# Product order in the feed-forward hidden layers on the tensor engine, and the order of the last vector-engine steps of each trip

A Trainium2 kernel in raw Bass, reviewed for correctness before it was run.

## The reference

~~~python
import numpy as np
import jax
import jax.numpy as jnp
def _softmax(x, axis=-1):
    return jax.nn.softmax(x, axis=axis)
def _gelu(x):
    return jax.nn.gelu(x, approximate=True)
def _silu(x):
    return jax.nn.silu(x)
def _sigmoid(x):
    return jax.nn.sigmoid(x)
def _layernorm(x, axis=-1, eps=1e-05):
    m = jnp.mean(x, axis=axis, keepdims=True)
    v = jnp.var(x, axis=axis, keepdims=True)
    return (x - m) / jnp.sqrt(v + eps)
def _scatter_add(tgt, idx, src, axis=0):
    return tgt.at[idx].add(src)
def _segment_sum(src, seg, n):
    return jax.ops.segment_sum(src, seg, n)
kernel_name = 'mk_sandwich_d1_jaxref_r8_e66c07'
def setup_inputs(seed: int=0):
    np.random.seed(seed)
    _w = jnp.asarray
    def _L0_attn_setup():
        import math
        import jax, jax.numpy as jnp
        import numpy as np
        DIM = 128
        HID = 256
        QK = 128
        G = 32
        B, N = (4, 512)
        NUM_BUCKETS = 32
        MAX_DIST = 128
        def _rel_pos_bias(rel_emb, g, scale):
            pos = jnp.arange(g)
            rel = pos[None, :] - pos[:, None]
            n = -rel
            nb = NUM_BUCKETS // 2
            ret = (n < 0).astype(jnp.int32) * nb
            n = jnp.abs(n)
            max_exact = nb // 2
            is_small = n < max_exact
            val_large = max_exact + (jnp.log(jnp.maximum(n, 1).astype(jnp.float32) / max_exact) / math.log(MAX_DIST / max_exact) * (nb - max_exact)).astype(jnp.int32)
            val_large = jnp.minimum(val_large, nb - 1)
            bucket = ret + jnp.where(is_small, n, val_large)
            return rel_emb[bucket, 0] * scale
        def _layernorm(x, g, b, eps=1e-05):
            mu = jnp.mean(x, axis=-1, keepdims=True)
            var = jnp.mean((x - mu) ** 2, axis=-1, keepdims=True)
            return (x - mu) * jax.lax.rsqrt(var + eps) * g + b
        key = jax.random.key(seed)
        ks = jax.random.split(key, 8)
        return {'x': jax.random.normal(ks[0], (B, N, DIM), dtype=jnp.float32), 'ln_g': jnp.ones((DIM,), jnp.float32), 'ln_b': jnp.zeros((DIM,), jnp.float32), 'W_h': jax.random.normal(ks[1], (DIM, 2 * HID), jnp.float32) * 0.02, 'b_h': jnp.zeros((2 * HID,), jnp.float32), 'W_qk': jax.random.normal(ks[2], (DIM, QK), jnp.float32) * 0.02, 'b_qk': jnp.zeros((QK,), jnp.float32), 'os_gamma': jax.random.normal(ks[3], (4, QK), jnp.float32) * 0.02, 'os_beta': jnp.zeros((4, QK), jnp.float32), 'rel_emb': jax.random.normal(ks[4], (NUM_BUCKETS, 1), jnp.float32) * 0.02, 'W_out': jax.random.normal(ks[5], (HID, DIM), jnp.float32) * 0.02, 'b_out': jnp.zeros((DIM,), jnp.float32)}
    _L0_attn_in = _L0_attn_setup()
    def _L0_ffn_setup():
        import jax, jax.numpy as jnp
        import numpy as np
        D_IN, D_HID = (128, 512)
        def _ternary(key, shape):
            return jax.random.randint(key, shape, -1, 2).astype(jnp.float32)
        def _tlin(x, w, s):
            return jnp.einsum('bsi,oi->bso', x, w) * s
        key = jax.random.key(seed)
        ks = jax.random.split(key, 12)
        inv = lambda fan: 1.0 / np.sqrt(fan).astype(np.float32)
        return {'x': jax.random.normal(ks[0], (4, 256, D_IN), dtype=jnp.float32), 'w1_w': _ternary(ks[1], (D_HID, D_IN)), 'w1_s': jax.random.uniform(ks[2], (D_HID,), dtype=jnp.float32) * inv(D_IN), 'w2_w': _ternary(ks[3], (D_HID, D_IN)), 'w2_s': jax.random.uniform(ks[4], (D_HID,), dtype=jnp.float32) * inv(D_IN), 'h1_w': _ternary(ks[5], (D_HID, D_HID)), 'h1_s': jax.random.uniform(ks[6], (D_HID,), dtype=jnp.float32) * inv(D_HID), 'h2_w': _ternary(ks[7], (D_HID, D_HID)), 'h2_s': jax.random.uniform(ks[8], (D_HID,), dtype=jnp.float32) * inv(D_HID), 'w3_w': _ternary(ks[9], (D_IN, D_HID)), 'w3_s': jax.random.uniform(ks[10], (D_IN,), dtype=jnp.float32) * inv(D_HID)}
    _L0_ffn_in = _L0_ffn_setup()
    _d = {'L0_attn_x': _L0_attn_in['x'], 'L0_attn_ln_g': _L0_attn_in['ln_g'], 'L0_attn_ln_b': _L0_attn_in['ln_b'], 'L0_attn_W_h': _L0_attn_in['W_h'], 'L0_attn_b_h': _L0_attn_in['b_h'], 'L0_attn_W_qk': _L0_attn_in['W_qk'], 'L0_attn_b_qk': _L0_attn_in['b_qk'], 'L0_attn_os_gamma': _L0_attn_in['os_gamma'], 'L0_attn_os_beta': _L0_attn_in['os_beta'], 'L0_attn_rel_emb': _L0_attn_in['rel_emb'], 'L0_attn_W_out': _L0_attn_in['W_out'], 'L0_attn_b_out': _L0_attn_in['b_out'], 'L0_ffn_w1_w': _L0_ffn_in['w1_w'], 'L0_ffn_w1_s': _L0_ffn_in['w1_s'], 'L0_ffn_w2_w': _L0_ffn_in['w2_w'], 'L0_ffn_w2_s': _L0_ffn_in['w2_s'], 'L0_ffn_h1_w': _L0_ffn_in['h1_w'], 'L0_ffn_h1_s': _L0_ffn_in['h1_s'], 'L0_ffn_h2_w': _L0_ffn_in['h2_w'], 'L0_ffn_h2_s': _L0_ffn_in['h2_s'], 'L0_ffn_w3_w': _L0_ffn_in['w3_w'], 'L0_ffn_w3_s': _L0_ffn_in['w3_s']}
    _x0 = _d['L0_attn_x']
    _d['L0_attn_x'] = jax.random.normal(jax.random.fold_in(jax.random.key(seed), 1), (16, 256, 128), dtype=_x0.dtype)
    del _x0
    return _d
def reference(L0_attn_x, L0_attn_ln_g, L0_attn_ln_b, L0_attn_W_h, L0_attn_b_h, L0_attn_W_qk, L0_attn_b_qk, L0_attn_os_gamma, L0_attn_os_beta, L0_attn_rel_emb, L0_attn_W_out, L0_attn_b_out, L0_ffn_w1_w, L0_ffn_w1_s, L0_ffn_w2_w, L0_ffn_w2_s, L0_ffn_h1_w, L0_ffn_h1_s, L0_ffn_h2_w, L0_ffn_h2_s, L0_ffn_w3_w, L0_ffn_w3_s):
    def _L0_attn_ref(x, ln_g, ln_b, W_h, b_h, W_qk, b_qk, os_gamma, os_beta, rel_emb, W_out, b_out):
        import math
        import jax, jax.numpy as jnp
        import numpy as np
        DIM = 128
        HID = 256
        QK = 128
        G = 32
        B, N = (4, 512)
        NUM_BUCKETS = 32
        MAX_DIST = 128
        def _rel_pos_bias(rel_emb, g, scale):
            pos = jnp.arange(g)
            rel = pos[None, :] - pos[:, None]
            n = -rel
            nb = NUM_BUCKETS // 2
            ret = (n < 0).astype(jnp.int32) * nb
            n = jnp.abs(n)
            max_exact = nb // 2
            is_small = n < max_exact
            val_large = max_exact + (jnp.log(jnp.maximum(n, 1).astype(jnp.float32) / max_exact) / math.log(MAX_DIST / max_exact) * (nb - max_exact)).astype(jnp.int32)
            val_large = jnp.minimum(val_large, nb - 1)
            bucket = ret + jnp.where(is_small, n, val_large)
            return rel_emb[bucket, 0] * scale
        def _layernorm(x, g, b, eps=1e-05):
            mu = jnp.mean(x, axis=-1, keepdims=True)
            var = jnp.mean((x - mu) ** 2, axis=-1, keepdims=True)
            return (x - mu) * jax.lax.rsqrt(var + eps) * g + b
        b, n = (x.shape[0], x.shape[1])
        ng = n // G
        normed = _layernorm(x, ln_g, ln_b)
        hid = jax.nn.silu(normed @ W_h + b_h)
        v, gate = (hid[..., :HID], hid[..., HID:])
        qk = jax.nn.silu(normed @ W_qk + b_qk)
        heads = qk[..., None, :] * os_gamma + os_beta
        quad_q, lin_q, quad_k, lin_k = [heads[..., h, :] for h in range(4)]
        def grp(t):
            return t.reshape(b, ng, G, t.shape[-1])
        quad_q, quad_k, lin_q, lin_k, vg = map(grp, (quad_q, quad_k, lin_q, lin_k, v))
        sim = jnp.einsum('bgid,bgjd->bgij', quad_q, quad_k) / G
        sim = sim + _rel_pos_bias(rel_emb, G, QK ** 0.5)
        attn = jax.nn.relu(sim) ** 2
        quad_out = jnp.einsum('bgij,bgje->bgie', attn, vg)
        lin_kv = jnp.einsum('bgnd,bgne->bde', lin_k, vg) / n
        lin_out = jnp.einsum('bde,bgnd->bgne', lin_kv, lin_q)
        out = (quad_out + lin_out).reshape(b, n, HID)
        out = gate * out
        return out @ W_out + b_out + x
    def _L0_ffn_ref(x, w1_w, w1_s, w2_w, w2_s, h1_w, h1_s, h2_w, h2_s, w3_w, w3_s):
        import jax, jax.numpy as jnp
        import numpy as np
        D_IN, D_HID = (128, 512)
        def _ternary(key, shape):
            return jax.random.randint(key, shape, -1, 2).astype(jnp.float32)
        def _tlin(x, w, s):
            return jnp.einsum('bsi,oi->bso', x, w) * s
        h = jax.nn.silu(_tlin(x, w1_w, w1_s)) * _tlin(x, w2_w, w2_s)
        h = jax.nn.gelu(_tlin(h, h1_w, h1_s), approximate=False)
        h = jax.nn.gelu(_tlin(h, h2_w, h2_s), approximate=False)
        return _tlin(h, w3_w, w3_s)
    x = L0_attn_x
    x = x + _layernorm(_L0_attn_ref(_layernorm(x, axis=-1), L0_attn_ln_g, L0_attn_ln_b, L0_attn_W_h, L0_attn_b_h, L0_attn_W_qk, L0_attn_b_qk, L0_attn_os_gamma, L0_attn_os_beta, L0_attn_rel_emb, L0_attn_W_out, L0_attn_b_out), axis=-1)
    x = x + _layernorm(_L0_ffn_ref(_layernorm(x, axis=-1), L0_ffn_w1_w, L0_ffn_w1_s, L0_ffn_w2_w, L0_ffn_w2_s, L0_ffn_h1_w, L0_ffn_h1_s, L0_ffn_h2_w, L0_ffn_h2_s, L0_ffn_w3_w, L0_ffn_w3_s), axis=-1)
    return x
_drawn_inputs = setup_inputs
def setup_inputs(seed=0):
    import zlib
    import numpy as np
    out = dict(_drawn_inputs(seed))
    spreads = {'L0_attn_ln_g': (1.0, 0.6),
     'L0_attn_ln_b': (0.0, 0.8),
     'L0_attn_b_h': (0.0, 0.8),
     'L0_attn_b_qk': (0.0, 2.0),
     'L0_attn_os_beta': (0.0, 0.8),
     'L0_attn_b_out': (0.0, 0.8)}
    factors = {'L0_attn_W_h': 8.0,
     'L0_attn_W_qk': 8.0,
     'L0_attn_os_gamma': 8.0,
     'L0_attn_rel_emb': 8.0,
     'L0_attn_W_out': 8.0}
    for name, (base, spread) in spreads.items():
        noise = np.random.default_rng([zlib.crc32(name.encode()), seed]).standard_normal(out[name].shape)
        drawn = base * np.exp(spread * noise) if base else spread * noise
        out[name] = jnp.asarray(drawn.astype(out[name].dtype))
    for name, factor in factors.items():
        out[name] = (out[name] * factor).astype(out[name].dtype)
    return out
~~~

## The kernel before

This version passed the check below.

Parts that the change does not touch are left out, as marked.

~~~python
from contextlib import ExitStack
import numpy as np
import concourse.bass as bass
from concourse import mybir
P = 128
DIM = 128
HID = 256
FFN = 512
TOKENS = 4096
ROW = 256
GROUP = 32
CHUNK = 512
CHUNKS = TOKENS // CHUNK
TILES = CHUNK // P
ROWS = CHUNK // ROW
KF = FFN // P
KH = HID // P
BUCKETS = 32
MAX_DIST = 128
EPS = 1e-5
WARM_UP = 10
MASKED = -1e38
W1, W2, H1, H2, W3 = 0, FFN, 2 * FFN, 2 * FFN + KF * FFN, 2 * FFN + 2 * KF * FFN
FFN_COLS = W3 + KF * DIM
FFN_PIECES = [(W1, H1), (H1, H2), (H2, FFN_COLS)]
WV, WG, WQK, WOUT = 0, HID, 2 * HID, 2 * HID + DIM
ATT_COLS = WOUT + KH * DIM
C_LNG, C_LNB, C_BG, C_BQK, C_GAMMA, C_BETA = 0, 1, 2, 4, 5, 9
C_S1, C_S2, C_SH1, C_SH2, C_S3 = 13, 17, 21, 25, 29
VEC_COLS = 30
QUAD_Q, LIN_Q, QUAD_K, LIN_K = range(4)
WHOLE = (slice(0, CHUNK), range(TILES), 0)
HALVES = [(CHUNKS - 1 + h, (slice(h * ROW, (h + 1) * ROW), range(2 * h, 2 * h + 2), 4 - 4 * h))
# ... lines 34 to 37 left out
ALU = mybir.AluOpType
ACT = mybir.ActivationFunctionType
AX_X = mybir.AxisListType.X
def build(nc, x, att_w, ffn_w, vectors, bias_v, b_out, rel_emb, one_hot, own_keys, identity, out):
    ctx = ExitStack()
    with ctx:
        def sb(name, shape, dt=F32):
            return ctx.enter_context(nc.sbuf_tensor(name, shape, dt))
        def sem(name):
            return ctx.enter_context(nc.semaphore(name))
# ... lines 48 to 62 left out
        BR = GROUP + 1
# ... lines 64 to 113 left out
        NORMS = ("x0", "x", "att", "x1", "ffn")
# ... lines 115 to 118 left out
        bank = [ctx.enter_context(nc.psum_tensor(f"bank{b}", [P, CHUNK], F32)) for b in range(8)]
        B_LAST, B_V, B_TURN1, B_KV, B_GATE, B_SIM, B_TURN, B_TOK = 0, (1, 2), 3, 5, (4, 5), 4, 6, 7
        B_REL, B_BIAS = (3, 0), 2
        B_LAST_Z, B_Z = 3, 1
# ... lines 123 to 165 left out
        def follows_another(i):
            return not (isinstance(i, int) and i == 0)
        def x_norm_of(i):
            return ("x", i - 1, x_in) if follows_another(i) else ("x0", 0, x_res)
        def turn1_bank(i):
            return B_TURN if isinstance(i, int) and i == CHUNKS - 1 else B_TURN1
        block = ctx.enter_context(nc.Block())
        @block.sync
        def _(sp):
            def load_x(i):
                if follows_another(i) and not (isinstance(i, int) and i == 1):
                    sp.wait_ge(x_hat_set, i)
                    sp.wait_ge(x_normed, i)
# ... lines 179 to 197 left out
            load_x(2)
            with sp.Fori(1, CHUNKS - 2) as i:
                load_residual(i)
                load_x(i + 2)
                store(i - 1)
            load_residual(CHUNKS - 2)
            store(CHUNKS - 3)
            load_residual(CHUNKS - 1)
            store(CHUNKS - 2)
            for f, (s, tiles, b) in HALVES:
                sp.wait_ge(out_ready, f + 1)
                sp.dma_start(out_chunks[CHUNKS - 1][:, tiles[0]:tiles[-1] + 1, :],
                             y_out[:, tiles[0]:tiles[-1] + 1, :]).then_inc(out_free, 16)
            sp.wait_ge(out_free, 16 * (CHUNKS + 2))
        @block.tensor
        def _(pe):
            def turn_x_hat(i):
                pe.wait_ge(x_hat_set, i + 1)
                for t in range(TILES):
                    last = pe.transpose(bank[B_TURN][:, cols(t)], x_hat[:, t, :], ident[:, :])
                last.then_inc(xt_ps, 1)
            def project_qk(i, after_projection=True):
                pe.wait_ge(xt_hi_set, i + 1)
                pe.wait_ge(xt_lo_set, i + 1)
                if after_projection and follows_another(i):
                    pe.wait_ge(y_att_set, i)
                ps = bank[B_TOK][:, :]
                w = slice(WQK, WQK + DIM)
                pe.matmul(ps, att_hi[:, w], xt_hi[:, :], start=True, stop=False)
                pe.matmul(ps, att_hi[:, w], xt_lo[:, :], start=False, stop=False)
                pe.matmul(ps, att_lo[:, w], xt_hi[:, :], start=False, stop=True).then_inc(qk_ps, 1)
            def project_v(i, tiles=range(TILES)):
                w = slice(WV, WV + HID)
                for t in tiles:
                    ps = bank[B_V[t // 2]][:, (t % 2) * HID:(t % 2 + 1) * HID]
                    pe.matmul(ps, xt_hi[:, cols(t)], att_hi[:, w], start=True, stop=False)
                    pe.matmul(ps, xt_lo[:, cols(t)], att_hi[:, w], start=False, stop=False)
                    pe.matmul(ps, xt_hi[:, cols(t)], att_lo[:, w], start=False, stop=False)
                    last = pe.matmul(ps, ones_r[:, :], bias_rows[:, :], start=False, stop=True)
                    if t % 2:
                        last.then_inc(v_ps, 1)
            def project_gate(i):
                for k in range(KH):
                    ps = bank[B_GATE[k]][:, :]
                    w = slice(WG + k * P, WG + (k + 1) * P)
                    pe.matmul(ps, att_hi[:, w], xt_hi[:, :], start=True, stop=False)
                    pe.matmul(ps, att_hi[:, w], xt_lo[:, :], start=False, stop=False)
                    pe.matmul(ps, att_lo[:, w], xt_hi[:, :], start=False, stop=True).then_inc(gate_ps, 1)
            def turn_keys(i):
                pe.wait_ge(lin_k_head, i + 1)
                for t in range(TILES):
                    last = pe.transpose(bank[B_TURN][:, cols(t)], head_t[:, LIN_K, cols(t)], ident[:, :])
                last.then_inc(lin_k_ps, 1)
            def similarities(i):
                pe.wait_ge(quad_heads, i + 1)
                pe.wait_ge(gate_set, KH * i + 1)
                for t in range(TILES):
                    last = pe.matmul(bank[B_SIM][:, cols(t)], head_t[:, QUAD_K, cols(t)],
                                     head_t[:, QUAD_Q, cols(t)], start=True, stop=True)
                last.then_inc(sim_ps, 1)
            def keys_values(i):
                pe.wait_ge(lin_k_set, i + 1)
                pe.wait_ge(v_set, 2 * i + 2)
                pe.wait_ge(gate_set, KH * i + KH)
                for r in range(ROWS):
                    for t in range(2):
                        last = pe.matmul(bank[B_KV][:, r * HID:(r + 1) * HID], lin_k[:, 2 * r + t, :],
                                         v_tok[:, 2 * r + t, :], start=(t == 0), stop=(t == 1))
                last.then_inc(kv_ps, 1)
            def mix(i):
                pe.wait_ge(attn_set, i + 1)
                for k in range(KH):
                    for t in range(TILES):
                        pe.matmul(bank[B_GATE[k]][:, cols(t)], v_tok[:, t, k * P:(k + 1) * P],
                                  attn[:, t, :], start=(t == 0), stop=False)
                    if k == 0:
                        pe.wait_ge(kv_set, i + 1)
                        pe.wait_ge(lin_q_head, i + 1)
                    for r in range(ROWS):
                        last = pe.matmul(bank[B_GATE[k]][:, r * ROW:(r + 1) * ROW],
                                         lin_kv[:, r, k * P:(k + 1) * P],
                                         head_t[:, LIN_Q, r * ROW:(r + 1) * ROW],
                                         start=False, stop=(r == ROWS - 1))
                    last.then_inc(mix_ps, 1)
            def project_out(i):
                pe.wait_ge(gated_set, KH * i + KH)
                for t in range(TILES):
                    for k in range(KH):
                        last = pe.matmul(bank[B_TOK][:, cols(t)], gated_t[:, k, cols(t)],
                                         att[:, WOUT + k * DIM:WOUT + (k + 1) * DIM],
                                         start=(k == 0), stop=(k == KH - 1))
                last.then_inc(proj_ps, 1)
            def turn_x1_hat(i):
                pe.wait_ge(x1_hat_set, i + 1)
                if isinstance(i, int) and i == CHUNKS - 1:
                    pe.wait_ge(lin_k_set, CHUNKS)
                for t in range(TILES):
                    last = pe.transpose(bank[turn1_bank(i)][:, cols(t)], x1_hat[:, t, :], ident[:, :])
                last.then_inc(x1t_ps, 1)
            def weigh(ps, at, hi, lo, start, stop, with_lo):
                w = slice(at, at + P)
                pe.matmul(ps, ffn_hi[:, w], hi, start=start, stop=False)
                if with_lo:
                    pe.matmul(ps, ffn_lo[:, w], hi, start=False, stop=False)
                return pe.matmul(ps, ffn_hi[:, w], lo, start=False, stop=stop)
            def gated_layer(f, with_lo, part=WHOLE, blocks=range(KF)):
                s, tiles, b0 = part
                for m in blocks:
                    for at, b, done in ((W1, 2 * m % 4, w1_ps), (W2, 2 * m % 4 + 1, w2_ps)):
                        if m >= 2 and at == W1:
                            pe.wait_ge(silu_set, KF * f + m - 1)
                        if m >= 2 and at == W2:
                            pe.wait_ge(h0_set, KF * f + m - 1)
                        weigh(bank[b0 + b][:, s], at + m * P, x1t_hi[:, s], x1t_lo[:, s], True, True,
                              with_lo).then_inc(done, 1)
            def hidden_layer(f, at, hi, lo, hi_set, lo_set, done, blocks, with_lo, part):
                s, tiles, b0 = part
                def product(m, k):
                    return weigh(bank[b0 + m][:, s], at + k * FFN + m * P, hi[:, k, s], lo[:, k, s],
                                 k == 0, k == KF - 1, with_lo)
                early = [m for m in blocks if m < KF - 1]
                for k in range(KF - 1):
                    pe.wait_ge(hi_set, KF * f + k + 1)
                    pe.wait_ge(lo_set, KF * f + k + 1)
                    product(early[0], k)
                for m in early[1:]:
                    for k in range(KF - 1):
                        product(m, k)
                pe.wait_ge(hi_set, KF * f + KF)
                pe.wait_ge(lo_set, KF * f + KF)
                for m in early:
                    product(m, KF - 1).then_inc(done, 1)
                if KF - 1 in blocks:
                    for k in range(KF):
                        last = product(KF - 1, k)
                    last.then_inc(done, 1)
            def first_hidden_layer(f, with_lo, part=WHOLE, blocks=range(KF)):
                pe.wait_ge(silu_set, KF * f + KF)
                pe.wait_ge(h0_set, KF * f + KF - 1)
                hidden_layer(f, H1, h0_hi, h0_lo, h0_hi_set, h0_lo_set, h1_ps, blocks, with_lo, part)
            def second_hidden_layer(f, with_lo, part=WHOLE):
                hidden_layer(f, H2, g1_hi, g1_lo, g1_hi_set, g1_lo_set, h2_ps, range(KF), with_lo, part)
            def last_layer(f, blocks, with_lo, part=WHOLE):
                s, tiles, b0 = part
                for k in blocks:
                    pe.wait_ge(g2_hi_set, KF * f + k + 1)
                    pe.wait_ge(g2_lo_set, KF * f + k + 1)
                    last = weigh(bank[b0 + B_LAST][:, s], W3 + k * DIM, g2_hi[:, k, s], g2_lo[:, k, s],
                                 k == 0, k == KF - 1, with_lo)
                if KF - 1 in blocks:
                    last.then_inc(w3_ps, 1)
            def turn_z(f, tiles, to_bank):
                pe.wait_ge(z_set, f + 1)
                for t in tiles:
                    last = pe.transpose(bank[to_bank][:, cols(t)], z_t[:, cols(t)], ident[:, :])
                last.then_inc(z_tok_ps, 1)
            pe.wait_ge(consts_set, 1)
            for n in range(WARM_UP):
                pe.matmul(bank[0][:, :], h0_hi[:, 0, 0:P], h0_hi[:, 0, :], start=True, stop=True)
            pe.wait_ge(att_in, 16)
            pe.wait_ge(lnb_set, 1)
            pe.matmul(bank[B_BIAS][0:BR, 0:HID], lnb_pair[:, :], att[:, WV:WV + HID],
                      start=True, stop=True).then_inc(bias_ps, 1)
            for k in range(KH + 1):
                last = pe.matmul(bank[B_BIAS][:, HID + k:HID + k + 1], att[:, WG + k * P:WG + (k + 1) * P],
                                 col(C_LNB), start=True, stop=True)
            last.then_inc(bias_ps, 1)
            pe.wait_ge(ident_in, 16)
            turn_x_hat(0)
            pe.wait_ge(rel_in, 48)
            pe.wait_ge(rel_wide_set, 1)
            for n in range(2):
                last = pe.matmul(bank[B_REL[n]][:, :], rel_wide[:, :], hot[:, n * CHUNK:(n + 1) * CHUNK],
                                 start=True, stop=True)
            last.then_inc(rel_ps, 1)
            pe.wait_ge(att_split, 1)
            project_qk(0)
            project_gate(0)
            pe.wait_ge(bias_split, 1)
            pe.wait_ge(gqk_set, 1)
            project_v(0)
            turn_x_hat(1)
            similarities(0)
            pe.wait_ge(xt_lo_set, 2)
            turn_keys(0)
            pe.wait_ge(qk_set, 1)
            project_qk(1, after_projection=False)
            keys_values(0)
            mix(0)
            pe.wait_ge(out_w_in, 16)
            pe.wait_ge(qk_set, 2)
            project_out(0)
            project_v(1)
            turn_keys(1)
            project_gate(1)
            similarities(1)
            keys_values(1)
            mix(1)
            turn_x1_hat(0)
            pe.wait_ge(lo_summed, len(FFN_PIECES))
            pe.matmul(bank[0][0:1, 0:len(FFN_PIECES)], ones[:, :], lo_sums[:, :],
                      start=True, stop=True).then_inc(lo_ps, 1)
            def steps(with_lo):
                def ffn_and_attention(i, ahead):
                    f = i - 1
                    pe.wait_ge(x1t_hi_set, f + 1)
                    pe.wait_ge(x1t_lo_set, f + 1)
                    gated_layer(f, with_lo)
                    project_out(i)
                    first_hidden_layer(f, with_lo)
                    if ahead:
                        turn_x_hat(i + 1)
                    second_hidden_layer(f, with_lo)
                    if ahead:
                        project_qk(i + 1)
                    last_layer(f, range(KF - 1), with_lo)
                    if ahead:
                        project_v(i + 1, range(TILES // 2))
                    else:
                        turn_x1_hat(i)
                    last_layer(f, [KF - 1], with_lo)
                    if ahead:
                        project_v(i + 1, range(TILES // 2, TILES))
                        pe.wait_ge(qk_set, i + 2)
                        turn_z(f, range(TILES), B_TOK)
                        turn_keys(i + 1)
                        project_gate(i + 1)
                        similarities(i + 1)
                        keys_values(i + 1)
                        turn_x1_hat(i)
                        mix(i + 1)
                with pe.Fori(1, CHUNKS - 1) as i:
                    ffn_and_attention(i, True)
                ffn_and_attention(CHUNKS - 1, False)
                (fa, a), (fb, b) = HALVES
                pe.wait_ge(x1t_hi_set, CHUNKS)
                pe.wait_ge(x1t_lo_set, CHUNKS)
                pe.wait_ge(y_att_set, CHUNKS)
                gated_layer(fa, with_lo, a, range(KF // 2))
                turn_z(CHUNKS - 2, range(TILES), B_LAST_Z)
                gated_layer(fa, with_lo, a, range(KF // 2, KF))
                gated_layer(fb, with_lo, b, range(1))
                first_hidden_layer(fa, with_lo, a, range(KF // 2))
                pe.wait_ge(z_hat_set, CHUNKS - 1)
                gated_layer(fb, with_lo, b, range(1, KF))
                first_hidden_layer(fa, with_lo, a, range(KF // 2, KF))
                first_hidden_layer(fb, with_lo, b)
                second_hidden_layer(fa, with_lo, a)
                second_hidden_layer(fb, with_lo, b)
                last_layer(fa, range(KF), with_lo, a)
                last_layer(fb, range(KF), with_lo, b)
                for f, (s, tiles, b0) in HALVES:
                    turn_z(f, tiles, b0 + B_Z)
            pe.wait_ge(lo_flag_set, 1)
            has_lo = pe.value_load(lo_flag[0:1, 0:1], min_val=0, max_val=1)
            with pe.If(has_lo):
# ... lines 454 to 457 left out
        def _(act):
# ... lines 459 to 490 left out
            def round_x1_hat(i):
                act.wait_ge(x1t_ps, i + 1)
                act.copy(x1t_hi[:, :], bank[turn1_bank(i)][:, :]).then_inc(x1t_hi_set, 1)
            def silu_w1(f, part=WHOLE):
                s, tiles, b0 = part
                for m in range(KF):
                    act.wait_ge(w1_ps, KF * f + m + 1)
                    act.activation(silu_t[:, m, s], bank[b0 + 2 * m % 4][:, s], ACT.Silu,
                                   scale=col(C_S1 + m)).then_inc(silu_set, 1)
            def gelus(f, ps_done, scale, hi, hi_set, part=WHOLE):
                s, tiles, b0 = part
                for m in range(KF):
# ... lines 503 to 505 left out
                    act.activation(hi[:, m, s], bank[b0 + m][:, s], ACT.Gelu,
                                   scale=col(scale + m)).then_inc(hi_set, 1)
            def scale_z(f, part=WHOLE):
                s, tiles, b0 = part
                act.wait_ge(w3_ps, f + 1)
# ... lines 511 to 542 left out
            sum_ffn_low(2)
            def step(i, ahead):
                silu_w1(i - 1)
                gelus(i - 1, h1_ps, C_SH1, g1_hi, g1_hi_set)
                if ahead:
                    round_x_hat(i + 1)
                gelus(i - 1, h2_ps, C_SH2, g2_hi, g2_hi_set)
                if ahead:
                    activations_qk(i + 1)
                    scale_z(i - 1)
# ... lines 553 to 570 left out
        def _(dve):
            def statistics(name, i, tile_of, tiles=range(TILES)):
# ... lines 573 to 579 left out
                last.then_inc(mv_done[name], 1)
            def normalize(name, to, tile_of, done, root=0, tiles=range(TILES)):
                for t in tiles:
                    last = dve.tensor_scalar(to[:, t, :], tile_of(t), mv[name][:, t, 0:1],
                                             rstd[name][:, root + t:root + t + 1],
                                             ALU.subtract, ALU.mult)
                last.then_inc(done, 1)
            def of(buffer):
                return lambda t: buffer[:, t, :]
            def of_bank(b):
                return lambda t: bank[b][:, cols(t)]
            def x_statistics(i):
                name, n, source = x_norm_of(i)
                if follows_another(i):
                    dve.wait_ge(x_loaded, 16 * i)
                else:
                    dve.wait_ge(res_loaded, 16)
                statistics(name, n, of(source))
# ... lines 598 to 610 left out
            def heads(i):
                dve.wait_ge(qk_set, i + 1)
                for h, done in ((LIN_K, lin_k_head), (QUAD_K, None), (QUAD_Q, quad_heads)):
                    last = dve.tensor_scalar(head_t[:, h, :], qk_t[:, :], col(C_GAMMA + h),
                                             col(C_BETA + h), ALU.mult, ALU.add)
                    if done is not None:
                        last.then_inc(done, 1)
            def attention(i):
                dve.wait_ge(sim_ps, i + 1)
# ... lines 620 to 652 left out
            def low_x1_hat(i):
                dve.wait_ge(x1t_hi_set, i + 1)
                dve.tensor_tensor(x1t_lo[:, :], bank[turn1_bank(i)][:, :], x1t_hi[:, :].bitcast(F32),
                                  ALU.subtract).then_inc(x1t_lo_set, 1)
            def gated_layer(f, part=WHOLE):
                s, tiles, b0 = part
                def product(m):
                    dve.wait_ge(silu_set, KF * f + m + 1)
                    dve.wait_ge(w2_ps, KF * f + m + 1)
                    dve.scalar_tensor_tensor(h0[:, m, s], bank[b0 + 2 * m % 4 + 1][:, s], col(C_S2 + m),
                                             silu_t[:, m, s], ALU.mult, ALU.mult).then_inc(h0_set, 1)
                def low(m):
                    dve.wait_ge(h0_hi_set, KF * f + m + 1)
                    dve.tensor_tensor(h0_lo[:, m, s], h0[:, m, s], h0_hi[:, m, s].bitcast(F32),
                                      ALU.subtract).then_inc(h0_lo_set, 1)
                product(0)
                for m in range(1, KF):
                    product(m)
                    low(m - 1)
                low(KF - 1)
            def low_gelu(f, m, hi, lo, hi_set, lo_set, part=WHOLE):
                s, tiles, b0 = part
                dve.wait_ge(hi_set, KF * f + m + 1)
                dve.tensor_tensor(lo[:, m, s], gelu_t[:, m, s], hi[:, m, s].bitcast(F32),
                                  ALU.subtract).then_inc(lo_set, 1)
            def z_statistics(f, b=B_TOK, tiles=range(TILES)):
                dve.wait_ge(z_tok_ps, f + 1)
                statistics("ffn", f, of_bank(b), tiles)
            def z_normalize(f, b=B_TOK, tiles=range(TILES)):
                dve.wait_ge(rstd_done["ffn"], f + 1)
                normalize("ffn", z_hat, of_bank(b), z_hat_set, tiles=tiles)
            dve.memset(h0_hi[:, 0, :].bitcast(F32), 1.0)
            dve.memset(minus_half[:, :], -0.5)
            dve.memset(ones[:, :], 1.0)
            dve.memset(ones_r[:, :].bitcast(F32), 1.0)
            dve.memset(lnb_pair[:, :], 0.0)
            dve.memset(rel_bias[:, :], MASKED)
            dve.memset(bias_raw[:, :], 0.0).then_inc(consts_set, 1)
            x_statistics(0)
            dve.wait_ge(consts_set, 1)
            dve.wait_ge(vec_in, 16)
            for c in (0, GROUP):
                last = dve.tensor_copy(lnb_pair[:, c:c + 1], col(C_LNB))
            last.then_inc(lnb_set, 1)
            dve.wait_ge(rel_in, 48)
            dve.tensor_scalar(rel_wide[:, :], rel[:, 0:1].broadcast_to([BUCKETS, P]), 1.0, None,
                              ALU.mult).then_inc(rel_wide_set, 1)
            dve.wait_ge(att_in, 16)
            dve.tensor_scalar(att_g, att[:, 0:WOUT], col(C_LNG), None, ALU.mult).then_inc(att_scaled, 1)
            x_statistics(1)
            x_normalize_twice(0)
            dve.wait_ge(att_rounded, 1)
            dve.tensor_tensor(att_lo[:, :], att_g, att_hi[:, :].bitcast(F32),
                              ALU.subtract).then_inc(att_split, 1)
            dve.wait_ge(bias_ps, 2)
            dve.wait_ge(bias_in, 32)
            dve.tensor_tensor(bias_gqk[:, :], bank[B_BIAS][:, HID:HID + KH + 1], col(C_BG, KH + 1), ALU.add).then_inc(gqk_set, 1)
            dve.tensor_tensor(bias_sum[:, :], bank[B_BIAS][0:BR, 0:HID], bias_raw[:, :], ALU.add).then_inc(bias_added, 1)
            low_x_hat(0)
            dve.wait_ge(bias_added, 1)
            dve.tensor_copy(bias_rnd[:, :], bias_sum[:, :])
            dve.tensor_copy(bias_rows[:, :], bias_sum[:, :]).then_inc(bias_added, 1)
            dve.wait_ge(bias_added, 2)
            dve.tensor_tensor(bias_rows[GROUP:BR, :], bias_sum[GROUP:BR, :],
                              bias_rnd[GROUP:BR, :].bitcast(F32), ALU.subtract).then_inc(bias_split, 1)
            x_normalize_twice(1)
            heads(0)
            x_normalize(0)
            dve.wait_ge(rel_ps, 1)
            half = GROUP // 2
            for n in range(2):
                last = dve.tensor_tensor(rel_picked[:, n * half:(n + 1) * half, :],
                                         bank[B_REL[n]][:, :].rearrange("p (q k) -> p q k", k=GROUP),
                                         own_key[:, :].unsqueeze(1).broadcast_to([P, half, GROUP]), ALU.mult)
            last.then_inc(rel_set, 1)
            dve.wait_ge(rel_set, 1)
            dve.reduce_sum(rel_group[:, :], rel_picked, AX_X).then_inc(rel_set, 1)
            dve.wait_ge(rel_set, 2)
            for g in range(P // GROUP):
                s = slice(g * GROUP, (g + 1) * GROUP)
                last = dve.tensor_scalar(rel_bias[s, s], rel_group[s, :], float(DIM) ** 0.5, None, ALU.mult)
            last.then_inc(rel_set, 1)
            low_x_hat(1)
            dve.wait_ge(rel_set, 3)
            attention(0)
            heads(1)
            x_normalize(1)
            gate_mix(0)
            add_x_norm(0)
            y_normalize(0)
            add_x(0)
            x1_statistics(0)
            attention(1)
            x1_normalize(0)
            low_x1_hat(0)
            dve.wait_ge(lo_ps, 1)
            dve.reduce_sum(lo_total[:, :], bank[0][0:1, 0:len(FFN_PIECES)], AX_X).then_inc(lo_total_set, 1)
            dve.wait_ge(lo_total_set, 1)
            dve.tensor_scalar(lo_flag[:, :], lo_total[:, :], 0.0, None, ALU.is_gt).then_inc(lo_flag_set, 1)
            def low_gelu1(f, m):
                low_gelu(f, m, g1_hi, g1_lo, g1_hi_set, g1_lo_set)
            def low_gelu2(f, m):
                low_gelu(f, m, g2_hi, g2_lo, g2_hi_set, g2_lo_set)
            def step(i, ahead):
                f = i - 1
                if ahead:
                    x_statistics(i + 1)
                gate_mix(i)
                gated_layer(f)
                add_x_norm(i)
                low_gelu1(f, 0)
                if ahead:
                    x_normalize_twice(i + 1)
                low_gelu1(f, 1)
                y_normalize(i)
                low_gelu1(f, 2)
                add_x(i)
                low_gelu1(f, 3)
                x1_statistics(i)
                if ahead:
                    low_x_hat(i + 1)
                    x_normalize(i + 1)
                low_gelu2(f, 0)
                low_gelu2(f, 1)
                x1_normalize(i)
                low_gelu2(f, 2)
                low_gelu2(f, 3)
                if ahead:
                    heads(i + 1)
                    z_statistics(f)
                    attention(i + 1)
                low_x1_hat(i)
                if ahead:
                    z_normalize(f)
            with dve.Fori(1, CHUNKS - 1) as i:
                step(i, True)
            step(CHUNKS - 1, False)
            (fa, a), (fb, b) = HALVES
            gated_layer(fa, a)
            z_statistics(CHUNKS - 2, B_LAST_Z)
            z_normalize(CHUNKS - 2, B_LAST_Z)
            gated_layer(fb, b)
            for hi, lo, hi_set, lo_set in ((g1_hi, g1_lo, g1_hi_set, g1_lo_set),
                                           (g2_hi, g2_lo, g2_hi_set, g2_lo_set)):
                for f, part in HALVES:
                    for m in range(KF):
                        low_gelu(f, m, hi, lo, hi_set, lo_set, part)
            for f, (s, tiles, b0) in HALVES:
                z_statistics(f, b0 + B_Z, tiles)
            for f, (s, tiles, b0) in HALVES:
                z_normalize(f, b0 + B_Z, tiles)
        @block.gpsimd
        def _(pool):
            def after(semaphore, value):
                pool.wait_ge(semaphore, value)
                pool.sem_inc(waits_passed, 1)
            def root(name, i, twice=False, tiles=range(TILES)):
                after(mv_done[name], i + 1)
                a, b = tiles[0], tiles[-1] + 1
                last = pool.tensor_scalar(arg[name][:, a:b], mv[name][:, a:b, 1], 1.0, EPS,
                                          ALU.mult, ALU.add)
                if twice:
                    last = pool.tensor_scalar(arg[name][:, TILES:2 * TILES], mv[name][:, :, 1], 1.0 + EPS,
                                              EPS * EPS, ALU.mult, ALU.add)
                    b = 2 * TILES
                last.then_inc(arg_done[name], 1)
                pool.wait_ge(arg_done[name], i + 1)
                pool.tensor_tensor(rstd[name][:, a:b], arg[name][:, a:b], minus_half[:, a:b],
                                   ALU.pow).then_inc(rstd_done[name], 1)
            def root_x(i):
                name, n, source = x_norm_of(i)
                root(name, n, twice=True)
            def add_b_out(i):
                pool.wait_ge(x_normed, i + 1)
                if follows_another(i):
                    pool.wait_ge(y_att_set, i)
                pool.tensor_tensor(x_norm_b[:, :, :], x_norm[:, :, :],
                                   bout[:, :].unsqueeze(1).broadcast_to([P, TILES, DIM]),
                                   ALU.add).then_inc(norm_b_set, 1)
            def lin_q(i):
                after(qk_set, i + 1)
                pool.tensor_scalar(head_t[:, LIN_Q, :], qk_t[:, :], col(C_GAMMA + LIN_Q),
                                   col(C_BETA + LIN_Q), ALU.mult, ALU.add).then_inc(lin_q_head, 1)
            def round_h0(f, part=WHOLE):
                s, tiles, b0 = part
                for m in range(KF):
                    after(h0_set, KF * f + m + 1)
                    pool.tensor_scalar(h0_hi[:, m, s], h0[:, m, s], 1.0, 0.0,
                                       ALU.mult, ALU.add).then_inc(h0_hi_set, 1)
            def keep_x1(f):
                if follows_another(f):
                    pool.wait_ge(out_ready, f)
                after(x1_set, f + 1)
                pool.tensor_scalar(flat(x1_res), flat(x1), 1.0, 0.0, ALU.mult, ALU.add).then_inc(x1_kept, 1)
            def make_out(f):
                pool.wait_ge(z_hat_set, f + 1)
                pool.wait_ge(out_free, 16 * f + 16)
                pool.tensor_tensor(flat(y_out), flat(z_hat), flat(x1_res), ALU.add).then_inc(out_ready, 1)
            pool.wait_ge(consts_set, 1)
            root_x(0)
            pool.wait_ge(vec_in, 16)
            pool.wait_ge(bout_in, 16)
            root_x(1)
            lin_q(0)
            add_b_out(0)
            def low_ffn(p):
                a, b = FFN_PIECES[p]
                pool.wait_ge(ffn_rounded, p + 1)
                pool.tensor_tensor(ffn_lo[:, a:b], ffn[:, a:b], ffn_hi[:, a:b].bitcast(F32),
                                   ALU.subtract).then_inc(ffn_split, 1)
            low_ffn(0)
            low_ffn(1)
            pool.wait_ge(mix_ps, KH)
            lin_q(1)
            root("att", 0)
            add_b_out(1)
            root("x1", 0)
            keep_x1(0)
            low_ffn(2)
            def step(i, ahead):
                if ahead:
                    root_x(i + 1)
                round_h0(i - 1)
                root("att", i)
                root("x1", i)
                if ahead:
                    add_b_out(i + 1)
                    lin_q(i + 1)
                    root("ffn", i - 1)
                    make_out(i - 1)
                    keep_x1(i)
            with pool.Fori(1, CHUNKS - 1) as i:
                step(i, True)
            step(CHUNKS - 1, False)
            (fa, a), (fb, b) = HALVES
            round_h0(fa, a)
            root("ffn", CHUNKS - 2)
            round_h0(fb, b)
            make_out(CHUNKS - 2)
            keep_x1(CHUNKS - 1)
            for f, (s, tiles, b0) in HALVES:
                root("ffn", f, tiles=tiles)
            for f, (s, tiles, b0) in HALVES:
                pool.wait_ge(z_hat_set, f + 1)
                pool.wait_ge(out_free, 16 * CHUNKS)
                a, b = tiles[0], tiles[-1] + 1
                pool.tensor_tensor(y_out[:, a:b, :], z_hat[:, a:b, :], x1_res[:, a:b, :],
                                   ALU.add).then_inc(out_ready, 1)
def _bucket_table():
    pos = np.arange(GROUP)
    n = -(pos[None, :] - pos[:, None])
    nb = BUCKETS // 2
    ret = (n < 0).astype(np.int32) * nb
    n = np.abs(n)
# ... lines 907 to 918 left out
def kernel(**inputs):
# ... lines 920 to 924 left out
    layout = {
# ... lines 926 to 936 left out
        "own_keys": np.tile(np.eye(GROUP, dtype=np.float32), (P // GROUP, 1)),
# ... lines 938 to 941 left out
    for name, v in layout.items():
        v = np.ascontiguousarray(v)
        arrays[f"in_{name}"] = v
        args.append(nc.dram_tensor(f"in_{name}", v.shape, F32, kind="ExternalInput").ap())
    out = nc.dram_tensor("out_x", (TOKENS, DIM), F32, kind="ExternalOutput").ap()
# ... lines 947 to 950 left out
~~~

## The change

The hidden layers now hold back the last product of only two output blocks (one in the half-chunk tail). The remaining blocks run start to finish, so their results leave PSUM at staggered times and the activations overlap the matmuls. On the vector engine the normalisation of the feed-forward output moves ahead of the low part of the transposed x1. That lets the pool engine form the output sooner.

~~~diff
--- before.py
+++ after.py
@@ -314,24 +314,26 @@
                 s, tiles, b0 = part
                 def product(m, k):
                     return weigh(bank[b0 + m][:, s], at + k * FFN + m * P, hi[:, k, s], lo[:, k, s],
                                  k == 0, k == KF - 1, with_lo)
-                early = [m for m in blocks if m < KF - 1]
-                for k in range(KF - 1):
-                    pe.wait_ge(hi_set, KF * f + k + 1)
-                    pe.wait_ge(lo_set, KF * f + k + 1)
-                    product(early[0], k)
-                for m in early[1:]:
+                early = [m for m in blocks if m < (2 if part is WHOLE else 1)]
+                if early:
                     for k in range(KF - 1):
-                        product(m, k)
-                pe.wait_ge(hi_set, KF * f + KF)
-                pe.wait_ge(lo_set, KF * f + KF)
-                for m in early:
-                    product(m, KF - 1).then_inc(done, 1)
-                if KF - 1 in blocks:
-                    for k in range(KF):
-                        last = product(KF - 1, k)
-                    last.then_inc(done, 1)
+                        pe.wait_ge(hi_set, KF * f + k + 1)
+                        pe.wait_ge(lo_set, KF * f + k + 1)
+                        product(early[0], k)
+                    for m in early[1:]:
+                        for k in range(KF - 1):
+                            product(m, k)
+                    pe.wait_ge(hi_set, KF * f + KF)
+                    pe.wait_ge(lo_set, KF * f + KF)
+                    for m in early:
+                        product(m, KF - 1).then_inc(done, 1)
+                for m in blocks:
+                    if m not in early:
+                        for k in range(KF):
+                            last = product(m, k)
+                        last.then_inc(done, 1)
             def first_hidden_layer(f, with_lo, part=WHOLE, blocks=range(KF)):
                 pe.wait_ge(silu_set, KF * f + KF)
                 pe.wait_ge(h0_set, KF * f + KF - 1)
                 hidden_layer(f, H1, h0_hi, h0_lo, h0_hi_set, h0_lo_set, h1_ps, blocks, with_lo, part)
@@ -780,11 +782,10 @@
                 if ahead:
                     heads(i + 1)
                     z_statistics(f)
                     attention(i + 1)
+                    z_normalize(f)
                 low_x1_hat(i)
-                if ahead:
-                    z_normalize(f)
             with dve.Fori(1, CHUNKS - 1) as i:
                 step(i, True)
             step(CHUNKS - 1, False)
             (fa, a), (fb, b) = HALVES
~~~

## The check

The check is the build for the chip, then a run in the instruction-level simulator with its race detector on. The run must end, and the outputs must be finite and agree with the reference within bounds. The ways it can end:

A. it passes
B. a data race: two accesses to the same memory (SBUF, PSUM or DRAM) that nothing orders, a PSUM bank conflict among them
C. a semaphore race: a wait that different increments can meet, or an increment or clear that is not ordered with a wait and can change what the wait sees
D. deadlock or hang: instructions wait on each other for ever, whether the build finds the cycle, the simulator stops, or the run times out
E. NaN or inf turns up in an output or on the way
F. wrong values: finite, but they differ from the reference by more than the check allows
G. a read of memory that was never written or still holds another tile's data, or an access out of bounds
H. the build refuses the kernel: no space, an operand or instruction that the hardware rules do not allow, or a check of the builder such as low-precision accumulation
I. the chip stops the program with an error

## The review, before the run

**Completeness and order of products in `hidden_layer`.** For WHOLE, `early` is [0, 1], and blocks 2 and 3 run complete afterwards. For a half it is [0] or [].
- `part is WHOLE` holds, because the default tuple is passed through unchanged.
- Every (m, k) is issued once. k runs 0..3 within each block, so start, stop and summation order are unchanged.
- `done` rises once per block in the order 0, 1, 2, 3, as the ACT waits `KF * f + m + 1` expect.

**The call with no waits.** `first_hidden_layer(fa, with_lo, a, range(KF // 2, KF))` gives `early == []` and skips both waits. The earlier call with `range(KF // 2)` had `early == [0]`. It already waited on the same in-order engine for `h0_hi_set` and `h0_lo_set` at `KF * fa + KF`. `fb` and both `second_hidden_layer` half calls contain block 0, so they wait themselves.

**PSUM banks, first hidden layer.**
- `silu_set` at KF frees the W1 banks 0 and 2. `h0_set` at KF-1 covers m=2 and frees bank 1.
- Bank 3 is still read by DVE's product(3). Block 3 starts only after `h0_hi_set` at KF, which Pool raises after `h0_set` KF.
- In the tail, banks 6 and 7 are covered by the earlier call's waits.

**PSUM banks, second hidden layer.**
- Bank 0 is written after `g1_hi_set` +1, and bank 1 after +3.
- Banks 2 and 3 are written after +4. ACT has finished each bank before it is overwritten.
- Two accumulation groups stay open only in separate banks, so the bank-wide clear of written bits described in the Trainium skill's PSUM page does no harm.
- While ACT reads bank 0 after the first `done`, PE writes banks 1, 2 or 3.

**Reuse of `gelu_t`, g1 and h0.** The first `done` of the second layer still follows the wait for all four `g1_lo_set` increments. ACT therefore cannot overwrite `gelu_t` before DVE has used it. The next chunk's writes to h0 and g1 depend on later in-order PE work. The two halves use separate columns.

**Moved `z_normalize(f)`: deadlock.** It waits for `rstd_done["ffn"]` at f+1, from Pool's `root("ffn", i - 1)`.
- Before that, Pool needs `mv_done` for x, att and x1, plus `h0_set`, `x_normed` i+2, `y_att_set` i+1 and `qk_set` i+2.
- The DVE signals among these come from earlier in the same step. `qk_set` comes from ACT after the second gelus, whose PE inputs are also earlier.
- `h0_set` needs `x1t_lo_set` at i, which is the previous step's `low_x1_hat`. Nothing in the chain needs `low_x1_hat(i)`, so there is no cycle.

**Moved `z_normalize(f)`: races.**
- It reads bank 7. After `turn_z` PE writes banks 6, 4, 5 and 3, then 0 to 3 in the next trip's `gated_layer`, until `project_out(i+1)`, which waits for `gated_set` from `gate_mix(i+1)`. That still follows `z_normalize` on DVE.
- `z_hat` is last read by `make_out(f-1)`, which precedes `root("ffn", f)` on Pool. The rstd wait therefore orders the overwrite.
- `mv["ffn"]` is ordered by the same wait.

**Later `low_x1_hat(i)`.** It reads bank 3 and `x1t_hi`, and writes `x1t_lo`. PE's next write to bank 3 follows `pe.wait_ge(x1t_lo_set, f + 1)` in the next trip. `x1t_hi` is rewritten only after a later PE transpose behind that wait. `z_hat_set` now comes before `low_x1_hat`, but its visible waiters use it for z data only: Pool's `make_out` and its tail loop, and PE's tail wait before it reuses bank 3.

**Tail.** `step(CHUNKS - 1, False)` keeps its order, since `z_normalize` was skipped there before as well. The wait `z_hat_set >= CHUNKS - 1` still matches seven increments (f = 0..6).

**Shapes, memory, numerics.** No operand, layout or allocation changes, and the arithmetic is identical.

The place deserving least trust is the unguarded `early == []` path. It is sound because the previous call on the same engine waited.

A 94%, B 2%, C 1%, D 1.5%, E 0.3%, F 0.6%, G 0.2%, H 0.3%, I 0.1%.

Forecast: A.

## The result

The version passed the check.

## Which parts matter

Each of these was run through the same check:

- the change without its part at lines 318 to 333 (from `early = [m for m in blocks if m < KF - 1]`) of the kernel before: passed the check
- the change without its part at lines 784 to 786 (from `low_x1_hat(i)`) of the kernel before: passed the check

## Why

All three runs passed: the full change, the change without its hidden-layer part, and the change without its vector-engine part. Neither part depends on the other. The slips named below were not run.

**Every product once, `done` in block order.** For a whole chunk `early` is [0, 1]. Each gets k = 0..2 first, then `product(m, KF - 1).then_inc(done, 1)`, and then blocks 2 and 3 run complete. Within a block k still runs 0..3, so the start and stop flags and the sum are unchanged. `silu_w1`-style counting in ACT expects increments in block order, and the order stays 0, 1, 2, 3. If the complete blocks came before the held-back ones, ACT would take the first `done` as block 0 and read a bank whose group is still open.

**The call without waits.** `first_hidden_layer(fa, with_lo, a, range(KF // 2, KF))` has an empty `early`, so the `h0_hi_set` and `h0_lo_set` waits are skipped. The earlier call with `range(KF // 2)` has `early == [0]` and passed both waits at `KF * f + KF` on the same engine. Swapping those two calls would let PE read the later h0 parts with nothing ordering them.

**PSUM banks.** In the first hidden layer DVE's last product reads bank 3, or bank 7 in half a. The wait `pe.wait_ge(h0_set, KF * f + KF - 1)` does not cover that read. Block 3 is written only after `h0_hi_set` reaches `KF * f + KF`, and Pool raises that after `after(h0_set, KF * f + m + 1)` for m = 3. In the second layer of a whole chunk bank 1 is written after `g1_hi_set` + 3, and banks 2 and 3 after + 4. Holding back block 3 as well would write bank 3 after only three increments, while its last reader may still be running.

**`gelu_t`.** Every second-layer call contains block 0, so its first `done` follows all four `g1_lo_set` increments. ACT cannot start the second gelus before DVE has used `gelu_t`.

**The moved `z_normalize(f)`.** On DVE it now stands after `attention(i + 1)` and before `low_x1_hat(i)`. It waits for Pool's `root("ffn", i - 1)`. What Pool needs before that comes from earlier in the DVE step, or from `qk_set`, which ACT raises after the second gelus. None of it needs `low_x1_hat(i)`, so no cycle forms. Moving `z_normalize` ahead of `z_statistics` would have made one, since Pool's root waits for those statistics.

Bank 7, which it reads, is next written by `project_out(i + 1)`, behind `gated_set`, which depends on the later `gate_mix(i + 1)`. The reuse of `z_hat` is ordered by `keep_x1`, whose `pool.wait_ge(out_ready, f)` shows the previous `make_out` complete before the next `root("ffn", ...)`.

**The later `low_x1_hat(i)`.** PE reaches bank 3 again only in the next trip's gated layer, behind `pe.wait_ge(x1t_lo_set, f + 1)`. Without that wait, bank 3 and `x1t_lo` would be exposed in the old order as well as the new one.

**Not settled.** No run shows whether either part makes the kernel faster. The bodies of `gate_mix`, `attention` and parts of the ACT program are left out above, so their share of the ordering is inferred from the names and waits that are visible.

## On a chip

The pass shows that the simulator's race detector found no conflict and that the simulated values agree. The Trainium skill's PSUM page says hardware does not arbitrate two engines on one bank and quadrant but raises an error, so on a chip the banks depend on the same semaphore waits holding under real timing. No run on a chip is shown.

## The review in hindsight

The forecast was right. Two steps decided it. One was following the empty `early` list to the earlier call on the same in-order engine, which had "already waited". The other was listing what Pool needs before `root("ffn", i - 1)` and finding that "Nothing in the chain needs `low_x1_hat(i)`". Together they closed the read without a wait and the possible deadlock, which were two of the new risks.

One argument has a second ground in the code. For `z_hat` the review leaned on `make_out(f-1)` preceding `root("ffn", f)` in Pool's program order. The second ground is a completion wait: `keep_x1` executes `pool.wait_ge(out_ready, f)` between the two, and `out_ready` is raised by `make_out` itself. With real numbers, in trip i = 2 `z_normalize(1)` overwrites `z_hat`. Its reader `make_out(0)` ran in trip 1, and `keep_x1(1)` in that trip waited for `out_ready` at 1. The conclusion is unchanged.

## What to carry to other kernels

When a loop is reordered so that some calls take a path without waits, list every caller's arguments and find the earlier wait on the same engine that covers each such call. When an instruction moves within one engine's step, list what its wait needs on every other engine and check that none of it now lies behind the instruction. For each PSUM bank, count which increment releases the last reader before the new first write, and check that completion signals still rise in the order in which the consumer counts them.
